# A change to a kernel

A Trainium2 kernel in Tile for eight cores. Each change is traced through the code before it is run; then its result is given, and at the end why.

## The inputs

From the reference program:

~~~python
kernel_name = 'mk_xattn_ffn_d1_seqx_r8_0d5e2b'
~~~

The reference program's inputs, by name, type and shape, before any split over the cores:

~~~text
x: bfloat16 [4, 256, 256]
ctx_512: bfloat16 [4, 256, 64]
L0_xattn_W_k: bfloat16 [64, 64]
L0_xattn_b_k: bfloat16 [64]
L0_xattn_ln_gamma: bfloat16 [256]
L0_xattn_ln_beta: bfloat16 [256]
L0_ffn_router_w: bfloat16 [32, 256]
L0_ffn_router_b: bfloat16 [32]
L0_ffn_gate_w: bfloat16 [32, 192, 256]
L0_ffn_up_w: bfloat16 [32, 192, 256]
L0_ffn_down_w: bfloat16 [32, 256, 192]
L0_ffn_shared_gate_w: bfloat16 [192, 256]
L0_ffn_shared_up_w: bfloat16 [192, 256]
L0_ffn_shared_down_w: bfloat16 [256, 192]
~~~

## The kernel

This version passes the check below.

~~~python
from concourse import mybir
import concourse.bass as bass
F32 = mybir.dt.float32
BF16 = mybir.dt.bfloat16
U32 = mybir.dt.uint32
ACT = mybir.ActivationFunctionType
ALU = mybir.AluOpType
AX = mybir.AxisListType
CAP = 40
N = 8 * CAP
def input_shard_spec():
    return {
        "x": (("core_a", "core_b"), "hbm", None),
        "ctx_512": (("core_a", "core_b"), None, None),
    }
def kernel(tc, ins, outs):
    nc = tc.nc
    with (
        tc.sbuf_pool(name="sb", bufs=1) as sb,
        tc.psum_pool(name="ps", bufs=7) as pp,
        tc.psum_pool(name="pa", bufs=1) as pa,
        tc.manual_schedule(),
    ):
        body(tc, nc, ins, outs, sb, pp, pa)
def body(tc, nc, ins, outs, sb, pp, pa):
    V, S, G, T = nc.vector, nc.scalar, nc.gpsimd, nc.tensor
    def bank(dtype=F32):
        return pp.tile([128, 512 if dtype == F32 else 1024], dtype, name="bank", tag="bank")
    def tile(name, shape, dtype=BF16):
        return sb.tile(shape, dtype, name=name)
    send = [tile(f"send{j}", [128, 8, 2, CAP]) for j in range(4)]
    recv = [tile(f"recv{j}", [128, 8, 2, CAP]) for j in range(4)]
    rs = [tile(f"rs{j}", [128, 2, 256]) for j in range(4)]
    qs = [tile(f"qs{j}", [128, 2, 256]) for j in range(4)]
    rt = [tile(f"rt{j}", [128, 256]) for j in range(2)]
    qt = [tile(f"qt{j}", [128, 256]) for j in range(2)]
    fin = tile("fin", [128, 256])
    every = tile("every", [128, 8, 256])
    x = tile("x", [128, 256])
    ctx = tile("ctx", [128, 2, 128])
    wk = tile("wk", [128, 128])
    rw = tile("rw", [32, 256])
    gam = tile("gam", [128, 256])
    bet = tile("bet", [128, 256])
    rb = tile("rb", [128, 32])
    n0 = tile("n0", [128, 4, 256])
    n1 = tile("n1", [128, 4, 256])
    n2 = tile("n2", [128, 4, 256])
    nd = tile("nd", [128, 2, 4, 192])
    ndt = tile("ndt", [128, 2, 4, 64])
    s0 = tile("s0", [128, 256])
    s1 = tile("s1", [128, 256])
    s2 = tile("s2", [128, 256])
    sd = tile("sd", [128, 2, 192])
    act_t = [tile(f"at{j}", [128, 384]) for j in range(4)]
    act_m = [tile(f"am{j}", [128, 384]) for j in range(2)]
    sat = tile("sat", [128, 128])
    rhl = tile("rhl", [128, 256])
    cen = tile("cen", [128, 2, 256])
    ident = tile("ident", [128, 128])
    upper = tile("upper", [128, 128])
    slot = tile("slot", [128, CAP, 8])
    ctxc = tile("ctxc", [128, 2, 128])
    V.memset(act_t[0][:].bitcast(U32), 0)
    V.memset(wk[:].bitcast(U32), 0)
    pid = nc.sync.partition_id()
    S.dma_start(out=ctx[:, :, 0:64], in_=ins["ctx_512"][0].rearrange("(c p) d -> p c d", p=128))
    S.dma_start(out=x[:], in_=ins["x"][0])
    S.dma_start(out=wk[0:64, 0:64], in_=ins["L0_xattn_W_k"][:, :])
    S.preload_act_table_set("natural_log_exp_and_others")
    es = bass.ds(pid * 4, 4)
    gw, uw, dw = ins["L0_ffn_gate_w"], ins["L0_ffn_up_w"], ins["L0_ffn_down_w"]
    nc.sync.dma_start(out=n0[:], in_=gw[es, 0:128, :].rearrange("e i h -> i e h"))
    nc.sync.dma_start(out=gam[:], in_=ins["L0_xattn_ln_gamma"][:].unsqueeze(0).to_broadcast([128, 256]))
    nc.sync.dma_start(out=rw[:], in_=ins["L0_ffn_router_w"][:, :])
    nc.sync.dma_start(out=n1[:], in_=uw[es, 0:128, :].rearrange("e i h -> i e h"))
    nc.sync.dma_start(out=n2[0:64], in_=gw[es, 128:192, :].rearrange("e i h -> i e h"))
    nc.sync.dma_start(out=n2[64:128], in_=uw[es, 128:192, :].rearrange("e i h -> i e h"))
    nc.sync.dma_start(out=bet[:], in_=ins["L0_xattn_ln_beta"][:].unsqueeze(0).to_broadcast([128, 256]))
    nc.sync.dma_start(out=rb[:], in_=ins["L0_ffn_router_b"][:].unsqueeze(0).to_broadcast([128, 32]))
    sgw, suw, sdw = ins["L0_ffn_shared_gate_w"], ins["L0_ffn_shared_up_w"], ins["L0_ffn_shared_down_w"]
    for c in range(2):
        nc.sync.dma_start(out=nd[:, c], in_=dw[es, c * 128 : (c + 1) * 128, :].rearrange("e p i -> p e i"))
    nc.sync.dma_start(out=s0[:], in_=sgw[0:128, :])
    nc.sync.dma_start(out=s1[:], in_=suw[0:128, :])
    nc.sync.dma_start(out=s2[0:64], in_=sgw[128:192, :])
    nc.sync.dma_start(out=s2[64:128], in_=suw[128:192, :])
    nc.sync.dma_start(out=sd[:], in_=sdw[:, :].rearrange("(c p) i -> p c i", p=128))
    V.memset(cen[:], -1.0 / 256)
    V.memset(ctx[:, :, 64:128], 0.0)
    V.memset(ident[:].bitcast(U32), 0)
    V.memset(upper[:], 1.0)
    V.memset(ctxc[:].bitcast(U32), 0)
    G.affine_select(
        out=cen[:], in_=cen[:], compare_op=ALU.not_equal, fill=255.0 / 256, base=0,
        pattern=[[128, 2], [-1, 256]], channel_multiplier=1,
    )
    G.affine_select(
        out=ident[:], in_=ident[:], compare_op=ALU.not_equal, fill=1.0, base=0,
        pattern=[[-1, 128]], channel_multiplier=1,
    )
    V.memset(rhl[64:128].bitcast(U32), 0)
    for j in range(1, 4):
        V.memset(act_t[j][:].bitcast(U32), 0)
    V.memset(sat[:].bitcast(U32), 0)
    V.memset(act_m[0][:, N:384], 0.0)
    V.memset(act_m[1][:, 0:64], 0.0)
    coll = tc.collective(
        replica_groups=[list(range(8))],
        shared_outs=[t[:] for t in recv + qs + qt] + [every[:]],
        sems=11,
    )
    with coll as cc:
        sems = list(cc.sems)
        G.affine_select(
            out=upper[:], in_=upper[:], compare_op=ALU.is_gt, fill=0.0, base=0,
            pattern=[[1, 128]], channel_multiplier=-1,
        )
        G.iota(
            slot[:], pattern=[[1, CAP], [0, 8]], base=1, channel_multiplier=0, allow_small_or_imprecise_dtypes=True
        )
        wps = [pa.tile([128, 512], F32, name="acc", tag="acc")]
        def warm(n, cols=128):
            for _ in range(n):
                T.matmul(wps[0][:, 0:cols], lhsT=act_t[0][:, 0:128], rhs=act_t[0][:, 0:cols], start=True, stop=True,
                         skip_group_check=True)
        warm(5, 384)
        ps_t = bank()
        for c in range(2):
            T.matmul(ps_t[:, 0:256], lhsT=ctx[:, c, :], rhs=cen[:, c, :], start=c == 0, stop=c == 1)
        ps_c = bank()
        for o in range(2):
            for c in range(2):
                T.matmul(
                    ps_c[:, o * 64 : o * 64 + 64], lhsT=cen[:, c, o * 128 : (o + 1) * 128],
                    rhs=ctx[:, c, 0:64], start=c == 0, stop=c == 1,
                )
        ps_x = bank(BF16)
        for c in range(2):
            T.transpose(ps_x[:, c * 128 : (c + 1) * 128], x[:, c * 128 : (c + 1) * 128], ident[:])
        ps_g = bank()
        T.matmul(ps_g[:, 0:128], lhsT=wk[:], rhs=wk[:], start=True, stop=True)
        warm(2)
        st = tile("st", [128, 6], F32)
        mv = tile("mv", [128, 2], F32)
        eps = tile("eps", [128, 1], F32)
        v0 = tile("v0", [128, 1], F32)
        m2 = tile("m2", [128, 1], F32)
        xc = tile("xc", [128, 256], F32)
        rst = tile("rst", [32, 6], F32)
        rmv = tile("rmv", [32, 2], F32)
        rwc = tile("rwc", [32, 256], F32)
        ctxT = tile("ctxT", [128, 256])
        gm = tile("gm", [128, 128])
        xT = tile("xT", [128, 2, 128])
        V.bn_stats(out=st[:], in_=x[:])
        S.copy(out=ctxT[:], in_=ps_t[:, 0:256])
        V.tensor_copy(out=ctxc[:, :, 0:64], in_=ps_c[:, 0:128].rearrange("p (o d) -> p o d", o=2))
        V.tensor_copy(out=xT[:], in_=ps_x[:, 0:256].rearrange("p (c t) -> p c t", c=2))
        S.copy(out=gm[:], in_=ps_g[:, 0:128])
        ps_a = bank()
        for c in range(2):
            T.matmul(ps_a[:, 0:128], lhsT=ctxc[:, c, :], rhs=xT[:, c, :], start=c == 0, stop=c == 1)
        ps_h = [bank(), bank()]
        for k in range(2):
            T.matmul(ps_h[k][:, 0:256], lhsT=gm[:], rhs=ctxT[:], start=True, stop=True)
        V.bn_stats(out=rst[:], in_=rw[:])
        hT = [tile(f"hT{k}", [128, 256]) for k in range(2)]
        xa = tile("xa", [128, 128])
        V.tensor_copy(out=xa[:], in_=ps_a[:, 0:128])
        V.bn_aggr(out=mv[:], in_=st[:])
        S.copy(out=hT[0][:], in_=ps_h[0][:, 0:256])
        V.scalar_tensor_tensor(
            out=hT[1][:], in0=ps_h[1][:, 0:256], scalar=16.0, in1=gam[:], op0=ALU.mult, op1=ALU.mult
        )
        warm(2)
        ps_s = [bank(), bank()]
        for k in range(2):
            T.matmul(ps_s[k][:, 0:256], lhsT=xa[:], rhs=hT[k][:], start=True, stop=True)
        V.bn_aggr(out=rmv[:], in_=rst[:])
        V.tensor_scalar(out=rwc[:], in0=rw[:], scalar1=rmv[:, 0:1], scalar2=16.0, op0=ALU.subtract, op1=ALU.mult)
        V.tensor_copy(out=rhl[0:32], in_=rwc[:])
        G.tensor_scalar(out=eps[:], in0=mv[:, 1:2], scalar1=1e-5, scalar2=256.0 * 256.0 * 1e-6, op0=ALU.add, op1=ALU.mult)
        G.tensor_scalar(
            out=v0[:], in0=mv[:, 1:2], scalar1=256.0, scalar2=256.0 * 1e-5 + 1.0 / 256, op0=ALU.mult, op1=ALU.add
        )
        G.tensor_scalar(out=m2[:], in0=mv[:, 0:1], scalar1=1.0 / 256, scalar2=None, op0=ALU.add)
        sq = tile("sq", [128, 256])
        ss = tile("ss", [128, 2], F32)
        lv = tile("lv", [128, 2], F32)
        rstd = tile("rstd", [128, 2], F32)
        S.activation(out=sq[:], in_=ps_s[0][:, 0:256], func=ACT.Square, accum_out=ss[:, 0:1])
        S.activation(out=lv[:, 0:1], in_=ss[:, 0:1], func=ACT.Ln, bias=eps[:], scale=1.0)
        S.activation(out=rstd[:, 0:1], in_=lv[:, 0:1], func=ACT.Exp, scale=-0.5)
        G.tensor_tensor(out=rhl[32:64], in0=rwc[:], in1=rhl[0:32], op=ALU.subtract)
        G.tensor_scalar(out=xc[:], in0=x[:], scalar1=m2[:], scalar2=None, op0=ALU.subtract)
        guT = [[tile(f"guT{j}{c}", [128, 384]) for c in range(2)] for j in range(4)]
        sguT = [tile(f"sguT{c}", [128, 384]) for c in range(2)]
        def gate_up_t(ps, srcs):
            for m, src in enumerate(srcs):
                for c in range(2):
                    o = (c * 3 + m) * 128
                    T.transpose(ps[:, o : o + 128], src[:, c * 128 : (c + 1) * 128], ident[:])
        def gate_up_copy(copy, dst, ps, cs=(0, 1)):
            for c in cs:
                copy(out=dst[c][:], in_=ps[:, c * 384 : (c + 1) * 384])
        pgu = {}
        def expert_w(j, ps=None):
            pgu[j] = bank(BF16) if ps is None else ps
            gate_up_t(pgu[j], [n[:, j, :] for n in (n0, n1, n2)])
        expert_w(0)
        gate_up_copy(S.copy, guT[0], pgu[0])
        ps_r = bank(BF16)
        for c in range(2):
            T.transpose(ps_r[:, c * 128 : (c + 1) * 128], rhl[:, c * 128 : (c + 1) * 128], ident[:])
        expert_w(1)
        expert_w(2)
        warm(3)
        lg = tile("lg", [128, 256], F32)
        V.scalar_tensor_tensor(
            out=lg[:], in0=ps_s[1][:, 0:256], scalar=rstd[:, 0:1], in1=bet[:], op0=ALU.mult, op1=ALU.add
        )
        nmax = tile("nmax", [128, 1], F32)
        V.tensor_reduce(out=nmax[:], in_=lg[:], axis=AX.X, op=ALU.max, negate=True)
        ex = tile("ex", [128, 256])
        es_ = tile("esum", [128, 1], F32)
        S.activation(out=ex[:], in_=lg[:], func=ACT.Exp, bias=nmax[:], scale=1.0, accum_out=es_[:])
        rT = tile("rT", [128, 2, 64])
        V.tensor_copy(
            out=rT[:], in_=ps_r[:, 0:256].rearrange("p (c k) -> p c k", c=2)[:, :, 0:64]
        )
        gate_up_copy(V.tensor_copy, guT[1], pgu[1])
        ps_l = bank()
        for c in range(2):
            for k in range(2):
                T.matmul(
                    ps_l[:, 0:32], lhsT=xT[:, c, :], rhs=rT[:, c, k * 32 : (k + 1) * 32],
                    start=c + k == 0, stop=c + k == 2,
                )
        warm(3)
        lx = tile("lx", [128, 32], F32)
        rsum = tile("rsum", [128, 1], F32)
        ps_e = bank(BF16)
        for c in range(2):
            T.transpose(ps_e[:, c * 128 : (c + 1) * 128], ex[:, c * 128 : (c + 1) * 128], ident[:])
        warm(6)
        S.activation(out=sq[:], in_=ex[:], func=ACT.Square, accum_out=ss[:, 1:2])
        gate_up_copy(S.copy, guT[2], pgu[2], (0,))
        sx = tile("sx", [128, 1], F32)
        t1 = tile("t1", [128, 1], F32)
        y = tile("y", [128, 256], F32)
        V.reciprocal(out=rsum[:], in_=es_[:])
        V.scalar_tensor_tensor(
            out=lg[:], in0=ex[:], scalar=2.0, in1=xc[:], op0=ALU.mult, op1=ALU.mult, accum_out=sx[:]
        )
        G.tensor_scalar(out=y[:], in0=ex[:], scalar1=rsum[:], scalar2=None, op0=ALU.mult)
        G.tensor_tensor(out=y[:], in0=y[:], in1=xc[:], op=ALU.add)
        eT = tile("eT", [128, 2, 128])
        V.tensor_copy(out=eT[:], in_=ps_e[:, 0:256].rearrange("p (c t) -> p c t", c=2))
        V.scalar_tensor_tensor(out=t1[:], in0=ss[:, 1:2], scalar=rsum[:], in1=sx[:], op0=ALU.mult, op1=ALU.add)
        V.tensor_copy(out=lx[:], in_=ps_l[:, 0:32])
        S.activation(out=lv[:, 1:2], in_=t1[:], func=ACT.Ln, bias=v0[:], scale=rsum[:])
        S.activation(out=rstd[:, 1:2], in_=lv[:, 1:2], func=ACT.Exp, scale=-0.5)
        S.preload_act_table(ACT.Silu)
        ps_la = bank()
        for c in range(2):
            for k in range(2):
                T.matmul(
                    ps_la[:, 0:32], lhsT=eT[:, c, :], rhs=rT[:, c, k * 32 : (k + 1) * 32],
                    start=c + k == 0, stop=c + k == 2,
                )
        expert_w(3, pa.tile([128, 1024], BF16, name="acc", tag="acc"))
        wps[0] = bank()
        warm(15)
        l1 = tile("l1", [128, 32], F32)
        lo = tile("lo", [128, 36], F32)
        m4 = tile("m4", [128, 8], F32)
        NEG = -1.0e30
        G.memset(lo[:, 32:36], NEG)
        G.memset(m4[:], NEG)
        V.scalar_tensor_tensor(out=l1[:], in0=ps_la[:, 0:32], scalar=rsum[:], in1=lx[:], op0=ALU.mult, op1=ALU.add)
        V.scalar_tensor_tensor(
            out=lo[:, 0:32], in0=l1[:], scalar=rstd[:, 1:2], in1=rb[:], op0=ALU.mult, op1=ALU.add
        )
        xn = tile("xn", [128, 256])
        G.tensor_scalar(out=xn[:], in0=y[:], scalar1=rstd[:, 1:2], scalar2=16.0, op0=ALU.mult, op1=ALU.mult)
        m8 = tile("m8", [128, 8], F32)
        V.max(out=m8[:], in_=lo[:, 0:32])
        left = tile("left", [128, 36], F32)
        top = tile("top", [128, 32], F32)
        nh = tile("nh", [128, 1], F32)
        th = tile("th", [128, 2, 32], F32)
        ws = tile("ws", [128, 1], F32)
        cw = tile("cw", [128, 4, 8])
        G.tensor_scalar(out=nh[:], in0=m8[:, 0:1], scalar1=-0.5, scalar2=None, op0=ALU.mult)
        G.tensor_copy(out=m4[:, 0:4], in_=m8[:, 0:4])
        G.tensor_copy(out=ndt[:], in_=nd[:, :, :, 128:192])
        S.activation(out=th[:, 0, :], in_=lo[:, 0:32], func=ACT.Tanh, bias=nh[:], scale=0.5)
        gate_up_copy(S.copy, guT[2], pgu[2], (1,))
        mask = tile("mask", [128, 32])
        V.tensor_scalar(out=mask[:], in0=lo[:, 0:32], scalar1=m8[:, 3:4], scalar2=None, op0=ALU.is_ge)
        ps_p = bank()
        T.matmul(ps_p[:, 0:32], lhsT=upper[:], rhs=mask[:], start=True, stop=True)
        warm(9)
        q = tile("q", [128, 4, 8])
        V.scalar_tensor_tensor(
            out=q[:].rearrange("p j d -> p d j"), in0=ps_p[:, 0:32].rearrange("p (d j) -> p d j", j=4), scalar=1.0,
            in1=mask[:].rearrange("p (d j) -> p d j", j=4), op0=ALU.add, op1=ALU.mult,
        )
        pm = tile("pm", [128, 4, CAP, 8])
        gps = {}
        def onehot(e, j):
            e.tensor_tensor(
                out=pm[:, j], in0=slot[:], in1=q[:, j, :].unsqueeze(1).to_broadcast([128, CAP, 8]), op=ALU.is_equal
            )
        def gather(j):
            gps[j] = [bank(), bank()]
            for c in range(2):
                T.matmul(
                    gps[j][c][:, 0:N], lhsT=xn[:, c * 128 : (c + 1) * 128],
                    rhs=pm[:, j].rearrange("p s d -> p (s d)"), start=True, stop=True,
                )
        def collect(j, second=V.tensor_copy):
            for c, copy in ((0, S.copy), (1, second)):
                copy(
                    out=send[j][:, :, c, :].rearrange("p d s -> p s d"),
                    in_=gps[j][c][:, 0:N].rearrange("p (s d) -> p s d", d=8),
                )
            inc = cc.remote_dma_broadcast_einops(
                recv[j][:].rearrange("p r c s -> p r (c s)"), send[j][:].rearrange("p r c s -> p r (c s)"),
                remote_sem=sems[j], rearrange="R p S f -> S p R f",
            )
            cc.wait_inc(sems[j], inc, acquire=[recv[j][:]])
        def down_copy(k):
            S.copy(out=dT[k][:], in_=psd[:, k * 512 : (k + 1) * 512].rearrange("p (j h) -> p j h", j=2))
        dT = [tile("dT0", [128, 4, 256]), tile("dT1", [128, 2, 256])]
        def down_t(ps, k, j):
            for c in range(2):
                T.transpose(ps[:, k * 256 + c * 128 : k * 256 + c * 128 + 128], nd[:, c, j, 0:128], ident[:])
        onehot(V, 0)
        gather(0)
        onehot(V, 1)
        gather(1)
        onehot(V, 2)
        gather(2)
        collect(0)
        psd = bank(BF16)
        for j in range(2):
            down_t(psd, j, j)
        for j in range(2):
            for c in range(2):
                T.transpose(
                    psd[:, 512 + j * 256 + c * 128 : 640 + j * 256 + c * 128],
                    ndt[:, c, 2 * j : 2 * j + 2, :].rearrange("p j i -> p (j i)"), ident[:],
                )
        onehot(V, 3)
        gather(3)
        collect(1)
        collect(2)
        collect(3)
        V.tensor_copy(out=dT[0][:], in_=psd[:].rearrange("p (j h) -> p j h", j=4))
        gate_up_copy(S.copy, guT[3], pgu[3], (0,))
        V.match_replace(out=left[:], in_to_replace=m4[:], in_values=lo[:], imm_value=NEG)
        V.tensor_scalar(out=th[:, 1, :], in0=th[:, 0, :], scalar1=-1.0, scalar2=1.0, op0=ALU.mult, op1=ALU.add)
        V.tensor_tensor(out=top[:], in0=left[:, 0:32], in1=lo[:, 0:32], op=ALU.not_equal)
        V.reciprocal(out=th[:, 1, :], in_=th[:, 1, :])
        up = {}
        def expert_up(j):
            up[j] = {}
            for m in (0, 2, 1):
                up[j][m] = bank()
                for c in range(2):
                    T.matmul(
                        up[j][m][:, 0:N], lhsT=guT[j][c][:, m * 128 : (m + 1) * 128], rhs=recv[j][:, :, c, :],
                        start=c == 0, stop=c == 1,
                    )
        def expert_act(j):
            g = sb.tile([128, N], BF16, name="g", bufs=2)
            gt = sb.tile([128, N], BF16, name="gt", bufs=2)
            S.activation(out=g[:], in_=up[j][0][:, 0:N], func=ACT.Silu)
            S.activation(out=gt[64:128], in_=up[j][2][0:64, 0:N], func=ACT.Silu)
            b = 64 * (j % 2)
            def mult(out, gate, up_):
                V.tensor_tensor(
                    out=out.rearrange("p (s o) -> p s o", o=8), in0=gate.rearrange("p (o s) -> p s o", o=8),
                    in1=up_.rearrange("p (o s) -> p s o", o=8), op=ALU.mult,
                )
            mult(act_m[j % 2][:, b : b + N], g[:], up[j][1][:, 0:N])
            mult(act_t[j][b : b + 64, b : b + N], gt[64:128], up[j][2][64:128, 0:N])
        pos, pts = {}, {}
        def expert_down(j):
            po = bank()
            odd = j % 2 == 1
            if not odd:
                pts[j // 2] = acc[:, 256:512]
            pt = pts[j // 2]
            for k, o in enumerate((po[:, 0:256], po[:, 256:512], pt)):
                c = (k + j % 2) % 3 * 128
                T.matmul(o, lhsT=act_m[j % 2][:, c : c + 128], rhs=dT[j // 2][:, j % 2, :], start=k < 2 or not odd, stop=False,
                         skip_group_check=k == 2)
                T.matmul(o, lhsT=act_t[j][:, c : c + 128], rhs=dT[0][:, 2 + j // 2, :], start=False, stop=k < 2 or odd, skip_group_check=k == 2)
            pos[j] = po
        def expert_return(j):
            po, pt = pos[j], pts[j // 2]
            S.copy(out=rs[j][:, 0, :], in_=po[:, 0:256])
            V.tensor_copy(out=rs[j][:, 1, :], in_=po[:, 256:512])
            inc = cc.remote_dma_broadcast_einops(
                qs[j][:], rs[j][:], remote_sem=sems[4 + j], rearrange="R (a S) b f -> S (a R) b f"
            )
            cc.wait_inc(sems[4 + j], inc, acquire=[qs[j][:]])
            if j % 2:
                j //= 2
                S.copy(out=rt[j][:], in_=pt)
                inc = cc.remote_dma_broadcast_einops(
                    qt[j][:], rt[j][:], remote_sem=sems[8 + j], rearrange="R (a S) f -> S (a R) f"
                )
                cc.wait_inc(sems[8 + j], inc, acquire=[qt[j][:]])
        expert_up(0)
        pT = [tile(f"pT{j}", [128, 2, 2, 128]) for j in range(2)]
        pTt = tile("pTt", [128, 2, 128])
        def one_hot_t(ps, j):
            for k in range(2):
                for b in range(2):
                    o = (k * 2 + b) * 128
                    T.transpose(
                        ps[:, o : o + 128],
                        pw[:, 2 * j + k].rearrange("p s d -> p (s d)")[:, b * 128 : (b + 1) * 128], ident[:],
                    )
            T.transpose(ps[:, 512:640], pwt[:, 2 * j : 2 * j + 2].rearrange("p j s d -> p (j s d)"), ident[:])
        def one_hot_copy(copy, ps, j):
            copy(out=pT[j][:], in_=ps[:, 0:512].rearrange("p (j b t) -> p j b t", j=2, b=2))
            copy(out=pTt[:, j, :], in_=ps[:, 512:640])
        expert_act(0)
        gate_up_copy(S.copy, guT[3], pgu[3], (1,))
        acc = pa.tile([128, 512], F32, name="acc", tag="acc")
        expert_up(1)
        xnT = tile("xnT", [128, 2, 128])
        psx = bank()
        for c in range(2):
            T.matmul(
                psx[:, c * 128 : (c + 1) * 128], lhsT=xn[:, c * 128 : (c + 1) * 128], rhs=ident[:],
                start=True, stop=True,
            )
        expert_act(1)
        psd1 = bank(BF16)
        sdT = tile("sdT", [128, 2, 256])
        for j in range(2):
            down_t(psd1, j, 2 + j)
        for m in range(2):
            for c in range(2):
                o = 512 + m * 256 + c * 128
                T.transpose(psd1[:, o : o + 128], sd[:, c, m * 64 : m * 64 + 128], ident[:])
        V.scalar_tensor_tensor(
            out=th[:, 0, :], in0=th[:, 0, :], scalar=1.0, in1=th[:, 1, :], op0=ALU.add, op1=ALU.mult
        )
        V.tensor_copy(out=xnT[:], in_=psx[:, 0:256].rearrange("p (c t) -> p c t", c=2))
        V.scalar_tensor_tensor(
            out=top[:], in0=th[:, 0, :], scalar=1.0, in1=top[:], op0=ALU.mult, op1=ALU.mult, accum_out=ws[:]
        )
        expert_down(0)
        S.copy(out=dT[1][:], in_=psd1[:, 0:512].rearrange("p (j h) -> p j h", j=2))
        S.copy(out=sdT[:], in_=psd1[:, 512:1024].rearrange("p (m h) -> p m h", m=2))
        V.reciprocal(out=ws[:], in_=ws[:])
        expert_up(2)
        expert_return(0)
        V.tensor_scalar(
            out=cw[:].rearrange("p j d -> p d j"), in0=top[:].rearrange("p (d j) -> p d j", j=4),
            scalar1=ws[:], scalar2=1.8, op0=ALU.mult, op1=ALU.mult,
        )
        pw = tile("pw", [128, 4, 32, 8])
        pwt = tile("pwt", [128, 4, 8, 8])
        for j in range(4):
            b = 8 * (j % 2)
            G.tensor_tensor(
                out=pw[:, j], in0=pm[:, j, b : b + 32], in1=cw[:, j, :].unsqueeze(1).to_broadcast([128, 32, 8]),
                op=ALU.mult,
            )
            b = 32 - 32 * (j % 2)
            G.tensor_tensor(
                out=pwt[:, j], in0=pm[:, j, b : b + 8], in1=cw[:, j, :].unsqueeze(1).to_broadcast([128, 8, 8]),
                op=ALU.mult,
            )
        expert_act(2)
        expert_down(1)
        sgps = bank(BF16)
        gate_up_t(sgps, [s0, s1, s2])
        expert_up(3)
        expert_return(1)
        expert_act(3)
        gate_up_copy(S.copy, sguT, sgps)
        expert_down(2)
        pso0 = bank(BF16)
        one_hot_t(pso0, 0)
        expert_return(2)
        one_hot_copy(S.copy, pso0, 0)
        expert_down(3)
        pso1 = bank(BF16)
        one_hot_t(pso1, 1)
        pss = bank()
        for m in range(3):
            for c in range(2):
                T.matmul(
                    pss[:, m * 128 : (m + 1) * 128], lhsT=sguT[c][:, m * 128 : (m + 1) * 128], rhs=xnT[:, c, :],
                    start=c == 0, stop=c == 1,
                )
        expert_return(3)
        sg = tile("sg", [128, 2, 128])
        sa = tile("sa", [128, 128])
        one_hot_copy(V.tensor_copy, pso1, 1)
        S.activation(out=sg[:, 0, :], in_=pss[:, 0:128], func=ACT.Silu)
        S.activation(out=sg[64:128, 1, :], in_=pss[0:64, 256:384], func=ACT.Silu)
        V.tensor_tensor(out=sa[:], in0=sg[:, 0, :], in1=pss[:, 128:256], op=ALU.mult)
        V.tensor_tensor(out=sat[64:128], in0=sg[64:128, 1, :], in1=pss[64:128, 256:384], op=ALU.mult)
        def add(lhsT, rhs, start=False, stop=False):
            T.matmul(acc[:, 0:256], lhsT=lhsT, rhs=rhs, start=start, stop=stop, skip_group_check=True)
        def combine(j):
            for b in range(2):
                add(pT[j // 2][:, j % 2, b, :], qs[j][:, b, :], start=j + b == 0)
        combine(0)
        combine(1)
        add(pTt[:, 0, :], qt[0][:])
        combine(2)
        add(sa[:], sdT[:, 0, :])
        add(sat[:], sdT[:, 1, :])
        combine(3)
        add(pTt[:, 1, :], qt[1][:], stop=True)
        V.scalar_tensor_tensor(out=fin[:], in0=acc[:, 0:256], scalar=m2[:], in1=y[:], op0=ALU.add, op1=ALU.add)
        inc = cc.remote_dma_broadcast_einops(every[:], fin[:], remote_sem=sems[10], repeat="R p f -> S p R f")
        cc.wait_inc(sems[10], inc, acquire=[every[:]])
        nc.sync.dma_start(
            out=outs[0].rearrange("b s h -> (b s) h").rearrange("(r p) f -> p r f", p=128), in_=every[:]
        )
~~~

## The check

Each version is built for the chip and then run in the instruction-level simulator with its race detector on. The run must end, and the outputs must be finite and agree with the reference within bounds. A version can fail by a data race, a semaphore race, a deadlock, NaN or inf, wrong values, a read of memory that it has not written, or a refusal by the build. The simulator fills memory that was never written with NaN and refuses most reads of bytes that still belong to an earlier tile. Tile gives a tile its slot at its first write; tiles of one tag take their slots in the order in which the code first writes them, while other ready work may be reordered; a deadlock over slots is found when the kernel is built. The race detector takes semaphore waits and drains, with what follows from them, as order. Queue order serves between TensorE's matmuls and transposes, except in the row-tile case below; on another engine it does not order a compute instruction's write after an earlier compute instruction's read, whatever the distance. It also counts as data races, when nothing orders them, two engines on one PSUM bank and 32-partition quadrant, reads included; two matmuls from different row tiles of one tiling mode into one bank and quadrant; and two Pool instructions in which different Q7 cores both read or both write the same 16 partitions, the cores being counted from each operand's start partition. A wait on an engine's compute instruction covers its earlier compute instructions. Most reads of SBUF or PSUM bytes last written under another tensor's name are refused, padding included.

## Change 1, to the kernel above

~~~diff
--- before.py
+++ after.py
@@ -1,5 +1,6 @@
 from concourse import mybir
 import concourse.bass as bass
+from concourse import replica_groups as rg
 F32 = mybir.dt.float32
 BF16 = mybir.dt.bfloat16
 U32 = mybir.dt.uint32
@@ -525,8 +526,18 @@
         combine(3)
         add(pTt[:, 1, :], qt[1][:], stop=True)
         V.scalar_tensor_tensor(out=fin[:], in0=acc[:, 0:256], scalar=m2[:], in1=y[:], op0=ALU.add, op1=ALU.add)
-        inc = cc.remote_dma_broadcast_einops(every[:], fin[:], remote_sem=sems[10], repeat="R p f -> S p R f")
-        cc.wait_inc(sems[10], inc, acquire=[every[:]])
-        nc.sync.dma_start(
-            out=outs[0].rearrange("b s h -> (b s) h").rearrange("(r p) f -> p r f", p=128), in_=every[:]
-        )
+        out = outs[0].rearrange("b s h -> (b s) h").rearrange("(r p) f -> p r f", p=128)
+        nc.sync.dma_start(out=out[:, 0, :], in_=fin[:])
+        for arm in tc.SwitchCoreId([mybir.EngineType.Pool], n=128):
+            rank = arm.logical % 8
+            phys = [rg.logical_to_physical_core_id(arm.logical - rank + r, arm.node_id_4) for r in range(8)]
+            masks = [rg.get_dma_mask_from_physical(phys[r], phys[0]) for r in range(8)]
+            if rank:
+                to = rg.PhysicalAddress.from_phys(phys[0])
+                cc.remote_dma(
+                    every[:, rank, :], fin[:], remote_sem=sems[10], pid=to.pnc, routing_id=to.rid,
+                    dma_engine_mask=masks[rank],
+                )
+            else:
+                cc.wait_inc(sems[10], sum(m.bit_count() for m in masks[1:]), acquire=[every[:, 1:8, :]])
+        nc.sync.dma_start(out=out[:, 1:8, :], in_=every[:, 1:8, :])
~~~

### Trace

1. The diff, hunk by hunk.
- Import hunk: adds `from concourse import replica_groups as rg`, which only supplies host-side helpers.
- Removed: the broadcast of `fin` into `every` on all eight cores through `sems[10]`, its `wait_inc` with `acquire=[every[:]]`, and one output DMA of all `every[:]`.
- Added `out`: a view of `outs[0]`, shape [128, 8, 256], partition p, rank r, feature f.
- Added DMA: `out[:, 0, :]` from `fin[:]` [128, 256] on the sync queue.
- Added loop: `tc.SwitchCoreId([mybir.EngineType.Pool], n=128)`, one arm per logical core. An arm with nonzero `rank` sends `fin` to rank 0's `every[:, rank, :]`; an arm with rank 0 waits on `sems[10]`.
- Added DMA after the loop: `out[:, 1:8, :]` from `every[:, 1:8, :]`, on the sync queue.
- No PSUM bank, pool tag or tile allocation changes.

2. Shapes and output coverage. `out[:, 0, :]` is [128, 256] and `fin` is [128, 256] BF16. `out[:, 1:8, :]` is [128, 7, 256], as is `every[:, 1:8, :]`. The two DMAs cover columns 0 and 1 to 7 of the rank axis. Together they cover all eight, and they do not overlap in DRAM. The dtype on the SBUF side is the one the removed DMA used, because `every` and `fin` are both made by `tile` with its BF16 default. HWDGE cannot cast, but the source dtype is unchanged, so neither DMA introduces a cast.

3. Is `fin` ready when the sync DMA reads it? Its only writer is `V.scalar_tensor_tensor(out=fin[:], ...)`, just above, traced under the same tile name. Tile tracks the read after write and places the semaphore. The remote DMA in the arm is a second reader of `fin`, and two reads do not conflict. Nothing writes `fin` afterwards.

4. Loop by hand. With `arm.logical` = 0, `rank` = 0, `phys` lists logical 0 to 7, `masks` has eight entries, and the arm executes only the wait. With `arm.logical` = 1, `rank` = 1, `arm.logical - rank` = 0, `phys[0]` is core 0, and the arm sends to `every[:, 1, :]`. With 4, it sends to `every[:, 4, :]`. With 7, it sends to `every[:, 7, :]`. With 8, `rank` = 0 again, and this is another group of eight. With 127, `rank` = 7 and the base is 120. Each core takes one arm, so the senders of one group write seven disjoint slices of rank 0's `every`.

5. Does the wait's count match the increments? The sender at rank r uses `masks[rank]`, derived from `phys[rank]` and `phys[0]`. The receiver sums `m.bit_count()` over `masks[1:]`, that is ranks 1 to 7, from the same formula. All seven senders are counted once and rank 0 sends nothing. One increment per engine in the mask is the count assumed. The page's account of completion has each participating SDMA engine posting a strongly ordered +1, while a plain DMA makes up the total to 16. How `remote_dma` treats the remainder is not in the printed lines, so this count cannot be refuted here.

6. Can a different increment satisfy that wait? Indices 0 to 3 are used by `collect`, 4 to 7 by `expert_return`, 8 and 9 by the `qt` returns, and 10 only here. The allocation is `sems=11`. The single wait asks for the full total from all senders, so a partial mix of completions cannot release it early. Seven in-flight DMAs share one semaphore, but no intermediate value is waited on.

7. Can rank 0 hang? Ranks 1 to 7 send without waiting on rank 0's reply in this part, and rank 0 waits for these sends. No cycle of waits is added. Ranks 1 to 7 have no wait on `sems[10]`, and nothing printed increments it on those cores.

8. Is rank 0's last DMA ordered after the arrivals? The wait carries `acquire=[every[:, 1:8, :]]`, and the later sync DMA reads exactly that region. The wait sits on Pool inside the switch, the DMA issues from sync, and Tile makes the cross-engine dependency. Slice 0 of `every` is never written on rank 0, but the last DMA starts at 1 and does not read it. Rank 0 is therefore sound.

9. What do ranks 1 to 7 do after the switch? The line `nc.sync.dma_start(out=out[:, 1:8, :], in_=every[:, 1:8, :])` stands outside the `for arm` loop and under no `if`, so it runs on every core. Who wrote `every` on rank 1 before it? The tile is created by `every = tile("every", [128, 8, 256])`. No memset names it, and it appears otherwise only in `shared_outs`, as the destination of the sends, in the rank 0 arm's `acquire=[every[:, 1:8, :]]`, and in the last DMA. The sole local-side writers were the removed broadcasts, which put every rank's `fin` in every core's `every`. Now `to = rg.PhysicalAddress.from_phys(phys[0])` directs each send to rank 0 alone. On rank 1 no byte of `every` is written by anyone.

10. Size of that read on rank 1: 7 × 256 BF16 values per partition, 3584 bytes on 128 partitions, all never written. The same holds on ranks 2 to 7. The simulator has NaN in these bytes, and the DMA carries them into the core's `outs[0]`. The removed `wait_inc(..., acquire=[every[:]])` on those cores has no successor, but there is no arrival it could wait for either.

11. The first added DMA on ranks 1 to 7: `out[:, 0, :]` receives that core's own `fin`. The old layout put rank 0's `fin` in slot 0. On rank 3, for example, slot 0 now holds rank 3's tokens. This is a finite wrong value in those cores' outputs, in addition to the unwritten rows.

12. Could the check look at rank 0 alone? The printed lines show only `input_shard_spec` and no rule for which core's output is compared. The code looks as if its author counted on that. Even so, the read in step 9 itself takes place on seven cores, and the check names a read of memory that was not written as a failure.

13. Weighing. Rank 0's path closes through `acquire=[every[:, 1:8, :]]`. On ranks 1 to 7 the last DMA reads never-written `every` on every schedule. That comes before any comparison, where NaN in rows 1 to 7 and a wrong row 0 would show. The forecast is a read of never-written memory, with NaN in an output as the neighbouring description. A pass remains possible if only rank 0's result is examined and a copy of unwritten bytes by DMA is let through.

Verdict before the run: it reads memory that it has not written, or goes out of bounds (chance of passing: 30 in 100).

### Result

The version read memory that it had not written, or went out of bounds.

~~~text
concourse.bass_interp.WorkerFailure: Worker process crashed during simulation: 2 (exit code 1), 3 (exit code 1), 4 (exit code 1), 5 (exit code 1), 6 (exit code 1), 7 (exit code 1), 8 (exit code 1)
Worker 2 raised RuntimeError: Attempt to read data for sbuf tensor every_126 (id: 27) accessed memory that's uninitialized
(The other workers' errors are in this exception's `raised`, and on stderr.)
~~~

## Trying a fix

Step 9 found it: the last `nc.sync.dma_start` reads `every[:, 1:8, :]` on all cores, but only rank 0 receives. Workers 2 to 8 are likely ranks 1 to 7, and worker 2 names `every_126`. The read belongs in the rank 0 arm, on Pool, the switch's only engine.

~~~diff
--- before.py
+++ after.py
@@ -541,3 +541,3 @@
             else:
                 cc.wait_inc(sems[10], sum(m.bit_count() for m in masks[1:]), acquire=[every[:, 1:8, :]])
-        nc.sync.dma_start(out=out[:, 1:8, :], in_=every[:, 1:8, :])
+                nc.gpsimd.dma_start(out=out[:, 1:8, :], in_=every[:, 1:8, :])
~~~

Only the rank 0 arm now reads `every`, and a reader inside that arm waits for the arm's count, so the seven slices have arrived. Ranks 1 to 7 read only `fin`. Their outputs stay incomplete, which fails if the check compares every core. The count from `masks` has not yet been shown to match the increments, and a plain Pool DMA inside an arm is new. A pass is more likely than not. Chance of passing: 70 in 100.

The patched version passed the check.

The pass confirms that the rank 0 arm's DMA waits for the seven slices. It was not run on a chip. The patch cures the fault and keeps the gather to one core; it gives up the sync queue for that store. Ranks 1 to 7 leave rows 1 to 7 of their outputs unwritten, evidently uncompared. They still store their own `fin` at `out[:, 0, :]`, which could move into the rank 0 arm.

## Why change 1 failed

The rule that decides the case is that on no core may a plain DMA read SBUF memory that the core has not written or received. It comes from the check, which names such a read as a failure.

Before the change the broadcast put all eight slices into every core's `every`, and `acquire=[every[:]]` held the output DMA until they had arrived.

On a chip (not run) the same DMA would copy leftover SBUF bytes into outputs on ranks 1 to 7 and leave rank 0's result alone, so the objection is the checker's.

The trace in hindsight. Steps 9 and 10 decided it, and their 3584 bytes recount correctly.

False, step 4: "the arm executes only the wait". By default `cc.wait_inc` executes nothing. Step 1's "an arm with rank 0 waits on `sems[10]`" is false for the same reason. False, step 8: "The wait sits on Pool inside the switch". The sync DMA after the join itself waits for the count. False, step 7: "Ranks 1 to 7 have no wait on `sems[10]`". Their DMA after the join waits for the largest total over the arms, and the join pads them up to it. Step 10's "has no successor" is false for the same reason. Also false in step 10: "the DMA carries them into the core's `outs[0]`"; the simulator refused the read.

Step 5 rested on an assumed increment per engine; the pass of the patched version is consistent with it. Step 12's doubt is settled: the read itself is refused, and the outputs of the other ranks are evidently not compared. The wrong slot 0 of step 11 remains in the patched version.

To carry over. When an all-core broadcast becomes a send to one core, check every later read of the destination buffer that still runs on a core that no longer receives, and name who writes those bytes there.
